# A change to a kernel

A Trainium2 kernel in raw Bass. Each change is traced through the code before it is run; then its result is given, and at the end why.

## The inputs

The reference program's inputs, by name, type and shape:

~~~text
x: float32 [100000, 32]
src: int32 [25000]
dst: int32 [25000]
edge_attr_10: float32 [25000, 10]
edge_attr_3: float32 [25000, 3]
edge_weight: float32 [25000]
L0_gnn_W1: float32 [10, 16]
L0_gnn_W2: float32 [16, 896]
L1_gnn_Wq: float32 [4, 32, 32]
L1_gnn_Wk: float32 [4, 32, 32]
L1_gnn_Wv: float32 [4, 32, 32]
L1_gnn_Wout: float32 [32, 32]
~~~

## The kernel

This version passes the check below. Parts that the changes do not touch are left out, as marked.

~~~python
import numpy as np
import concourse.bass as bass
from concourse import mybir
from contextlib import ExitStack
F32 = mybir.dt.float32
I32 = mybir.dt.int32
BF16 = mybir.dt.bfloat16
F16 = mybir.dt.float16
ALU = mybir.AluOpType
ACT = mybir.ActivationFunctionType
AX = mybir.AxisListType.X
P = 128
FEAT = 32
EMB = 10
HID = 16
MOUT = 8
HEADS = 4
EPS = 1e-5
TANH_GAIN = 1.593
PW_S = 0.17677669529663687
PW_V = 0.25
BIG = float(1 << 20)
FAR = 1.0e30
def build_gnn(nc, x, src, dst, attr10, attr3, weight, W1, W2, Wq, Wk, Wv, Wout, out):
    N = x.shape[0]
    E = src.shape[0]
    GA = 7
    T = -(-E // P)
    T = -(-T // (4 * GA)) * (4 * GA)
    TAIL = E - (P - 1) * T
    NG = T // GA
    SC = 4 * MOUT
    VU = 2 * MOUT
    OG = 3 * MOUT
    OUTS = 2 * OG
    ROW = FEAT + MOUT
    NR = 2 * GA
    SLOTS = 6
    UNITS = 5
    KU = SLOTS * VU
    TACT = 3
    NDV = GA - 1
    CH = 7
    NCH = UNITS * GA // CH
    RPP = N // P
    DR = -(-RPP // NG)
    ND = NG
    DLAST = RPP - (ND - 1) * DR
    DREM = N - P * RPP
    assert 0 < TAIL <= T and T % GA == 0 and 0 < DLAST < DR and DREM <= P and HEADS == 4
    assert N <= 4 * 25600 and UNITS * GA == CH * NCH
    HALF = T // 2
    CT = 14
    NCHUNK = T // CT
    PAIRS = CT // 2
    BTILES = 2 * CT
    NB = T // BTILES
    assert NB * BTILES == T and HALF <= P and 2 * T <= 512
    NONE_ROW = P * T
    rs = nc.dram_tensor("run_sums", [P * T + 1, FEAT], F32, kind="Internal").ap()
    src_cols = nc.dram_tensor("src_by_columns", [T, P], F32, kind="Internal").ap()
    ROUNDS1 = [n for n in range(1, NG) if n % 2 == 0][:12]
    D1 = len(ROUNDS1)
    slice_of_round = {n: d for d, n in enumerate(ROUNDS1)}
    GROUPS2 = [g for g in range(3, NG) if g % 3 != 2][:ND - D1]
    assert len(GROUPS2) == ND - D1
    slice_of_group = {g: D1 + i for i, g in enumerate(GROUPS2)}
    ctx = ExitStack()
    with ctx:
        def sb(name, shape, dt=F32):
            return ctx.enter_context(nc.sbuf_tensor(name, shape, dt))
        def pb(name, cols=512):
            return ctx.enter_context(nc.psum_tensor(name, [P, cols], F32))
        def sem(name):
            return ctx.enter_context(nc.semaphore(name))
        def part(area, at, *dims, parts=P):
            n = int(np.prod(dims))
            v = area[0:parts, at:at + n]
            names = "abcd"[:len(dims)]
            return v.rearrange(f"p ({' '.join(names)}) -> p {' '.join(names)}", **dict(zip(names, dims))) \
                if len(dims) > 1 else v
        idx_s = sb("src_index", [P, T], I32)
        idx_d = sb("dst_index", [P, T], I32)
        ridx = sb("sum_row_index", [P, T], I32)
        sidx = sb("scatter_index", [P, T], I32)
        fixidx = sb("fix_index", [P, 1], I32)
        rowidx = sb("first_row_index", [P, 1], I32)
        dstf = sb("dstf", [P, T])
        same = sb("same", [P, T + 1])
        same_far = sb("same_far", [P, T + 1])
        first_run = sb("first_run", [P, T])
        last_run = sb("last_run", [P, T])
        is_last = sb("is_last", [P, T])
        holds = sb("holds", [P, T])
        edge_i = sb("edge_i", [P, 2], I32)
        edge_f = sb("edge_f", [P, 2])
        crossing = sb("crossing", [P, 3, FEAT])
        first_dst = sb("first_dst", [P, 1])
        row_base = sb("row_base", [P, 1], I32)
        row_basef = sb("row_basef", [P, 2])
        xs = sb("x_rows", [P, T, 2, FEAT])
        run = sb("run", [P, T, FEAT])
        agg = sb("agg_or_stacks", [P, T * FEAT])
        h1d_area = sb("h1d_or_products", [P, T * FEAT])
        run_flat = run[:, :, :].rearrange("p t f -> p (t f)")
        aggr = part(agg, 0, T, FEAT)
        h1d = part(h1d_area, 0, T, FEAT)
        at = 0
        stack = part(agg, at, SLOTS * NR * ROW // 2).bitcast(BF16).rearrange("p (n s c) -> p n s c", s=SLOTS, c=VU)
        at += SLOTS * NR * ROW // 2
        stackT = [part(agg, at, UNITS * GA * P // 2, parts=KU).bitcast(BF16).rearrange("c (u e) -> c u e", e=P),
                  sb("stack_turned", [KU, UNITS * GA, P], BF16)]
        at += UNITS * GA * P // 2
        cen = part(agg, at, NR, FEAT)
        at += NR * FEAT
        sqr = part(agg, at, NR, FEAT)
        at += NR * FEAT
        hrow = part(agg, at, GA, UNITS, VU)
        at += NR * ROW
        rest = part(agg, at, UNITS * GA, VU)
        at += NR * ROW
        vprod = part(agg, at, GA, VU, 3)
        at += NR * MOUT * 3
        assert at <= T * FEAT
        hflat = hrow.rearrange("p t u c -> p (t u) c")
# ... lines 126 to 195 left out
        ust = sb("ust", [P, FEAT])
        stat = sb("stat", [P, 4, NR])
        stat_b = sb("stat_b", [P, 2, 4, GA])
        stat_d = sb("stat_d", [P, 4, T])
# ... lines 200 to 225 left out
        src_turned = part(run_flat, at, 2, P, parts=HALF)
        at += 2 * P
        v3 = part(run_flat, at, T, 3)
        at += 3 * T
        length2 = part(run_flat, at, T)
        at += T
        length = part(run_flat, at, T)
        at += T
        wqk = part(run_flat, at, 3, FEAT)
        at += 3 * FEAT
        wqkvT = part(run_flat, at, 3, P, parts=FEAT)
        at += 3 * P
        wout = part(run_flat, at, FEAT, parts=FEAT)
        at += FEAT
        gu = part(run_flat, at, 2, P, parts=FEAT)
        at += 2 * P
        assert at <= T * FEAT
        at = 0
        w2s = part(h1d_area, at, HID, OG, parts=SC)
        at += HID * OG
        w2d = part(h1d_area, at, HID, MOUT, parts=VU)
        at += HID * MOUT
        w2e = part(h1d_area, at, HID, MOUT, parts=VU)
        at += HID * MOUT
        w2v = part(h1d_area, at, HID, MOUT, parts=VU)
        at += HID * MOUT
        w2s_rest = part(h1d_area, at, HID, OG, parts=SC)
        at += HID * OG
        w2v_rest = part(h1d_area, at, HID, MOUT, parts=VU)
        at += HID * MOUT
        w2s_part = part(h1d_area, at, 3 * HID * OG // 2, parts=SC).bitcast(BF16).rearrange(
            "p (a j o) -> p a j o", a=3, o=OG)
        at += 3 * HID * OG // 2
        w2v_part = part(h1d_area, at, 3 * HID * MOUT // 2, parts=VU).bitcast(BF16).rearrange(
            "p (a j o) -> p a j o", a=3, o=MOUT)
        at += 3 * HID * MOUT // 2
        zero_row = part(h1d_area, at, FEAT, parts=1)
        at += FEAT
        assert at <= 2 * GA * HID * OG
        small = pb("small")
        turn = [pb("turnA"), pb("turnB")]
        tens = [pb("tens0", 1024), pb("tens1", 1024)]
        sums = pb("sums")
        outs = sums[:, 0:GA * OUTS].rearrange("p (t o) -> p t o", o=OUTS)
        parts_of = small[:, 384:384 + 2 * BTILES].rearrange("p (b t) -> p b t", b=2)
        s_pad = sem("edge_list_pads_set")
        s_padf = sem("feature_pads_set")
        s_dst = sem("dst_loaded")
        s_src = sem("src_loaded")
        s_prev = sem("dst_before_loaded")
        s_borders = sem("borders_loaded")
        s_feat = sem("edge_features_loaded")
        s_wz = sem("weight_buffers_zeroed")
        s_wl = sem("weights_loaded")
        s_w2p = sem("w2_parts_ready")
        s_w2 = sem("w2_stacks_loaded")
        s_wT = sem("attention_weights_turned")
        s_wTs = sem("turned_weights_on_sbuf")
        s_gps = sem("folded_weights_ready")
        s_gsb = sem("folded_weights_on_sbuf")
        s_gbd = sem("block_weights_loaded")
        s_flags = sem("partition_flags_ready")
        s_id0 = sem("identity_zeroed")
        s_id = sem("identity_ready")
        s_base = sem("row_bases_ready")
        s_vsq = sem("vector_norms_summed")
        s_vstd = sem("vector_norms_ready")
        s_cross = sem("crossing_flags_ready")
        s_crossT = sem("crossing_flags_turned")
        s_idx = sem("dst_index_ready")
        s_srcf = sem("src_as_floats")
        s_srcT = sem("src_turned")
        s_srcS = sem("turned_src_on_sbuf")
        s_srcD = sem("turned_src_in_dram")
        s_zero = sem("zero_row_ready")
        s_zeroD = sem("zero_row_in_dram")
        s_free0 = sem("prologue_buffers_free")
        s_gath = [sem(f"rows_gathered{g}") for g in range(NG)]
        s_cen = sem("centred")
        s_sq = sem("squared")
        s_pos = sem("positive_parts_ready")
        s_var = sem("variance_summed")
        s_std = sem("deviation_ready")
        s_h = sem("normalized_rows_ready")
        s_hi = sem("first_parts_ready")
        s_r1 = sem("first_rests_ready")
        s_mid = sem("second_parts_ready")
        s_lo = sem("stacks_ready")
        s_turn = sem("units_turned")
        s_turned = sem("turned_units_on_sbuf")
        s_tens = sem("tensor_product_ready")
        s_tfree = sem("tensor_product_read_by_vector")
        s_tact = sem("tensor_product_read_by_scalar")
        s_half = sem("first_tiles_halved")
        s_sumA = sem("first_tiles_summed")
        s_sumB = sem("outputs_summed")
        s_vmix = sem("outputs_read_by_vector")
        s_tanh = sem("gates_ready")
        s_same = sem("segment_flags_spread")
        s_run = sem("running_sums_ready")
        s_runc = sem("running_sums_kept")
        s_rs = sem("running_sums_in_dram")
        s_embT = sem("emb_turned")
        s_embS = sem("emb_on_sbuf")
        s_hps = sem("hidden_product_ready")
        s_hid = sem("hidden_ready")
        s_xl = [sem("dense_rows_loaded0"), sem("dense_rows_loaded1")]
        s_dcen = sem("dense_centred")
        s_dsq = sem("dense_squared")
        s_dvar = sem("dense_variance_summed")
        s_dstd = sem("dense_deviation_ready")
        s_ddone = sem("dense_rows_ready")
        s_dout = sem("dense_rows_stored")
        s_firsts = sem("first_run_sums_gathered")
        s_ends = sem("segment_ends_ready")
        s_endT = sem("segment_ends_turned")
        s_carT = sem("carries_scanned")
        s_car = sem("carries_ready")
        s_fix = sem("fix_rows_ready")
        s_fixd = sem("fix_rows_scattered")
        s_back = sem("running_sums_reloaded")
        s_vb = sem("src_spread")
        s_S = sem("steps_ready")
        s_diff = sem("differences_ready")
        s_cnt = sem("counts_ready")
        s_ridx = sem("sum_rows_found")
        s_dc = sem("dst_centred")
        s_dq = sem("dst_squared")
        s_dv = sem("dst_variance_summed")
        s_dd = sem("dst_deviation_ready")
        s_h1d = sem("dst_h_ready")
        s_bc = sem("src_centred")
        s_bq = sem("src_squared")
        s_bv = sem("src_variance_summed")
        s_bd = sem("src_deviation_ready")
        s_hdT = sem("dst_rows_turned")
        s_hdS = sem("turned_dst_rows_on_sbuf")
        s_q = sem("query_ready")
        s_qfree = sem("query_read")
        s_sm = sem("max_subtracted")
        s_e = sem("exponentials_ready")
        s_z = sem("weighted_rows_ready")
        s_zT = sem("weighted_rows_turned")
        s_zS = sem("turned_weighted_rows_on_sbuf")
        s_y = sem("edge_outputs_ready")
        s_yread = sem("edge_outputs_read")
        s_yflag = sem("output_flags_spread")
        s_yfree = sem("output_flags_used")
        s_orow = sem("output_rows_ready")
        s_osc = sem("output_rows_scattered")
        block = ctx.enter_context(nc.Block())
        def pieces_of(n):
            return ((0, 112), (112, n))
        def edge_loads(eng, dest, source, s):
            w = 1 if len(source.shape) == 1 else source.shape[1]
            flat = source if w == 1 else source.rearrange("e c -> (e c)")
            for a, b in pieces_of(P - 1):
                v = flat[a * T * w:b * T * w].rearrange("(p n) -> p n", p=b - a)
                eng.dma_start(dest[a:b, 0:T * w], v).then_inc(s, 16)
            v = flat[(P - 1) * T * w:E * w].rearrange("(p n) -> p n", p=1)
            eng.dma_start(dest[P - 1:P, 0:TAIL * w], v).then_inc(s, 16)
        def cols(ap, g, n=GA):
            return ap[:, g * n:(g + 1) * n]
        def spread(ap, axis, dims):
            full = [slice(None)] * (len(ap.shape) + 1)
            full[axis] = None
            return ap[tuple(full)].to_broadcast(dims)
        def tile_read(t):
            g, r = divmod(t, GA)
            if r == TACT:
                return None, g + 1
            return NDV * g + (r if r < TACT else r - 1) + 1, None
        N_LOADS = 2 * 3 + 2 + GA + 3 + 1
        N_STACKS = 3 * SLOTS
# ... lines 400 to 419 left out
            for place, which in enumerate((0, 0, 1, 1, 2, 0)):
                rows = slice(place * VU, (place + 1) * VU)
                for u in range(2):
                    sp.dma_start(w_s[rows, u, :, :], w2s_part[u * VU:(u + 1) * VU, which]).then_inc(s_w2, 16)
                sp.dma_start(w_v[rows, :, :], w2v_part[:, which]).then_inc(s_w2, 16)
            xrows = x[0:P * RPP, :].rearrange("(p r) f -> p (r f)", p=P)
            orows = out[0:P * RPP, :].rearrange("(p r) f -> p (r f)", p=P)
            def rows_of(d):
                return DLAST if d == ND - 1 else DR
            def load(d):
                n = rows_of(d)
                sp.dma_start(xin[:, d % 2, 0:n, :].rearrange("p r f -> p (r f)"),
                             xrows[:, d * DR * FEAT:(d * DR + n) * FEAT]).then_inc(s_xl[d % 2], 16)
                if d == ND - 1:
                    sp.dma_start(xin[0:DREM, d % 2, DLAST, :], x[P * RPP:N, :]).then_inc(s_xl[d % 2], 16)
            def store(d):
                n = rows_of(d)
                sp.wait_ge(s_ddone, d + 1)
                sp.dma_start(orows[:, d * DR * FEAT:(d * DR + n) * FEAT],
                             xin[:, d % 2, 0:n, :].rearrange("p r f -> p (r f)")).then_inc(s_dout, 16)
                if d == ND - 1:
                    sp.dma_start(out[P * RPP:N, :], xin[0:DREM, d % 2, DLAST, :]).then_inc(s_dout, 16)
            def reload(d):
                if d < ND:
                    sp.wait_ge(s_dout, 16 * (d - 1))
                    load(d)
            load(0)
            load(1)
            sp.wait_ge(s_zero, 1)
            sp.dma_start(rs[NONE_ROW:NONE_ROW + 1, :], zero_row).then_inc(s_zeroD, 16)
            sp.wait_ge(s_srcS, 1)
            for a in range(2):
                sp.dma_start(src_cols[a * HALF:(a + 1) * HALF, :], src_turned[:, a, :]).then_inc(s_srcD, 16)
            sp.wait_ge(s_srcD, 32)
            def spread_src(c):
                sp.dma_start(vb[:, :], src_cols[c * CT:(c + 1) * CT, :].rearrange("(o t) e -> o (t e)", o=1)
                             .to_broadcast([P, CT * P])).then_inc(s_vb, 16)
            spread_src(0)
            for g in range(NG):
                if g in slice_of_round:
                    d = slice_of_round[g]
                    store(d)
                    reload(d + 2)
                sp.wait_ge(s_runc, g + 1)
                sp.dma_start(cols(rs_rows, g), cols(run, g)).then_inc(s_rs, 16)
            chunk = 1
            for c in range(1, 5):
                sp.wait_ge(s_S, c)
                sp.wait_ge(s_diff, PAIRS * c)
                spread_src(c)
                if c == 1:
                    sp.wait_ge(s_fixd, 16)
                    sp.dma_start(run[:, :, :], rs_rows).then_inc(s_back, 16)
                chunk = c + 1
            for g in range(NG):
                if g in slice_of_group:
                    d = slice_of_group[g]
                    store(d)
                    reload(d + 2)
                if g % 2 == 1 and chunk < NCHUNK:
                    sp.wait_ge(s_S, chunk)
                    sp.wait_ge(s_diff, PAIRS * chunk)
                    spread_src(chunk)
                    chunk += 1
            assert chunk == NCHUNK
            sp.wait_ge(s_dout, 16 * (ND + 1))
        @block.gpsimd
        def _(pool):
            nc.gpsimd.memset(ident[:], 0.0).then_inc(s_id0, 1)
            nc.gpsimd.iota(row_base[:], [[0, 1]], base=0, channel_multiplier=T).then_inc(s_base, 1)
            pool.wait_ge(s_id0, 1)
            nc.gpsimd.affine_select(out=ident[:], in_=ident[:], compare_op=ALU.not_equal, fill=1.0, base=0,
                                    pattern=[[-1, P]], channel_multiplier=1).then_inc(s_id, 1)
            pool.wait_ge(s_id, 1)
            nc.gpsimd.tensor_copy(identb[:], ident[:]).then_inc(s_id, 1)
            pool.wait_ge(s_src, 16 * 3)
            pool.wait_ge(s_idx, 1)
            for t in range(T):
                for side, idx in enumerate((idx_s, idx_d)):
                    nc.gpsimd.indirect_dma_start(
                        xs[:, t, side, :], None, x, bass.IndirectOffsetOnAxis(ap=idx[:, t:t + 1], axis=0)
                    ).then_inc(s_gath[t // GA], 16)
            pool.wait_ge(s_rs, 16 * NG)
            nc.gpsimd.indirect_dma_start(
                ends[:, 1, :], None, rs, bass.IndirectOffsetOnAxis(ap=rowidx[:, 0:1], axis=0)
            ).then_inc(s_firsts, 16)
            pool.wait_ge(s_fix, 1)
            nc.gpsimd.indirect_dma_start(
                rs, bass.IndirectOffsetOnAxis(ap=rowidx[:, 0:1], axis=0), fixrow[:], None
            ).then_inc(s_fixd, 16)
            pool.wait_ge(s_fixd, 16)
            pool.wait_ge(s_zeroD, 16)
            for t in range(T):
                if t % BTILES == 0:
                    pool.wait_ge(s_ridx, t // BTILES + 1)
                nc.gpsimd.indirect_dma_start(
                    aggr[:, t, :], None, rs, bass.IndirectOffsetOnAxis(ap=ridx[:, t:t + 1], axis=0)
                ).then_inc(s_gath[t // GA], 16)
            pool.wait_ge(s_dout, 16 * (ND + 1))
            for t in range(T):
                if t % GA == 0:
                    pool.wait_ge(s_orow, t // GA + 1)
                nc.gpsimd.indirect_dma_start(
                    out, bass.IndirectOffsetOnAxis(ap=sidx[:, t:t + 1], axis=0), aggr[:, t, :], None,
                    bounds_check=N - 1, oob_is_err=False
                ).then_inc(s_osc, 16)
            pool.wait_ge(s_fix, 2)
            nc.gpsimd.indirect_dma_start(
                out, bass.IndirectOffsetOnAxis(ap=fixidx[:, 0:1], axis=0), fixrow[:], None,
                bounds_check=N - 1, oob_is_err=False
            ).then_inc(s_osc, 16)
            pool.wait_ge(s_osc, 16 * (T + 1))
        @block.scalar
        def _(act):
            act.wait_ge(s_wz, 1)
            loads = []
            def load(dest, source):
                act.dma_start(dest, source).then_inc(s_wl, 16)
                loads.append(1)
            w2_rows = W2.rearrange("j (i u w) -> i u j w", i=7, w=MOUT)
            WA_S, WB_S, WA_G, WB_G, WC, WD, WE = range(7)
            load(w2d, w2_rows[WD])
            load(w2e, w2_rows[WE])
            for rows, plan in ((slice(0, VU), (WA_S, WA_G, WC)), (slice(VU, SC), (WB_S, WB_G, WE))):
                for col, which in enumerate(plan):
                    load(w2s[rows, :, col * MOUT:(col + 1) * MOUT], w2_rows[which])
            for t in range(GA):
                load(w1bd[t * EMB:(t + 1) * EMB, t * HID:(t + 1) * HID], W1)
            for a, w in enumerate((Wq, Wk, Wv)):
                load(wqk[:, a, :], w.rearrange("h f o -> (h f) o"))
            load(wout, Wout)
            assert len(loads) == N_LOADS
            act.wait_ge(s_vsq, 1)
            nc.scalar.activation(length, length2, ACT.Sqrt).then_inc(s_vstd, 1)
            act.wait_ge(s_srcT, 1)
            nc.scalar.copy(src_turned, turn[1][0:HALF, 0:2 * P].rearrange("p (a e) -> p a e", a=2)).then_inc(s_srcS, 1)
            act.wait_ge(s_wT, 1)
            nc.scalar.copy(wqkvT, turn[0][0:FEAT, 0:3 * P].rearrange("p (a e) -> p a e", a=3)).then_inc(s_wTs, 1)
            act.wait_ge(s_gps, 1)
            nc.scalar.activation(gu[:, 0, :], sums[0:FEAT, 0:P], ACT.Copy, scale=float(FEAT) ** -0.5)
            nc.scalar.activation(gu[:, 1, :], sums[0:FEAT, P:2 * P], ACT.Copy,
                                 scale=1.0 / HEADS).then_inc(s_gsb, 1)
            act.wait_ge(s_gsb, 1)
            for t in range(4):
                rows = slice(t * FEAT, (t + 1) * FEAT)
                act.dma_start(gbd[rows, t, :], gu[:, 0, :]).then_inc(s_gbd, 16)
                act.dma_start(ust[rows, :], gu[:, 1, rows]).then_inc(s_gbd, 16)
            def square(n):
                act.wait_ge(s_cen, n + 1)
                nc.scalar.activation(sqr, cen, ACT.Square).then_inc(s_sq, 1)
                nc.scalar.activation(cen, cen, ACT.Relu).then_inc(s_pos, 1)
            def deviation(n):
                act.wait_ge(s_var, n + 1)
                nc.scalar.activation(stat[:, 2, :], stat[:, 1, :], ACT.Sqrt, bias=eps[:, 0:1],
                                     scale=1.0 / FEAT).then_inc(s_std, 1)
            def dense_square(d):
                act.wait_ge(s_dcen, d + 1)
                nc.scalar.activation(dsqr[:], dcen[:], ACT.Square).then_inc(s_dsq, 1)
            def dense_deviation(d):
                act.wait_ge(s_dvar, d + 1)
                nc.scalar.activation(dstat[:, 2, :], dstat[:, 1, :], ACT.Sqrt, bias=eps[:, 0:1],
                                     scale=1.0 / FEAT).then_inc(s_dstd, 1)
            def take_emb(n):
                act.wait_ge(s_embT, n + 1)
                nc.scalar.copy(embT[:], small[0:GA * EMB, 0:P]).then_inc(s_embS, 1)
            def hidden(n):
                act.wait_ge(s_hps, n + 1)
                if n > 1:
                    act.wait_ge(s_tfree, NDV * (n - 1))
                nc.scalar.activation(hid[:, n % 2].rearrange("p t j -> p (t j)"), small[:, P:P + GA * HID], ACT.Relu,
                                     scale=2.0 ** 0.5 / (4 * EMB ** 0.5)).then_inc(s_hid, 1)
            def first_parts(n):
                act.wait_ge(s_h, n + 1)
                nc.scalar.copy(stack[:, :, 0:SLOTS:2, :], spread(hflat, 2, [P, UNITS * GA, 3, VU])).then_inc(s_hi, 1)
            def second_parts(n):
                act.wait_ge(s_r1, n + 1)
                nc.scalar.copy(stack[:, :, 1:4:2, :], spread(rest, 2, [P, UNITS * GA, 2, VU])).then_inc(s_mid, 1)
            def turned(n, chunks):
                for c in chunks:
                    q = n * NCH + c
                    act.wait_ge(s_turn, q + 1)
                    nc.scalar.copy(stackT[n % 2][:, c * CH:(c + 1) * CH, :].rearrange("c u e -> c (u e)"),
                                   turn[q % 2][0:KU, :].bitcast(BF16)[:, 0:CH * P]).then_inc(s_turned, 1)
            def multiply(g):
                m = g * GA + TACT
                act.wait_ge(s_tens, m + 1)
                if g > 0:
                    act.wait_ge(s_sumB, g)
                bank = tens[m % 2][:, :].rearrange("p (a c) -> p a c", a=2)
                for j in range(HID):
                    last = nc.scalar.activation(prod[:, 2 * TACT:2 * TACT + 2, j, :], bank[:, :, j * OG:(j + 1) * OG],
                                                ACT.Copy, scale=hid[:, g % 2, TACT, j:j + 1])
                last.then_inc(s_tact, 1)
            def flags(g):
                if g > 1:
                    act.wait_ge(s_run, g - 1)
                nc.scalar.copy(sameT[:, g % 2, :, 1:], cols(same, g)[:, None, :].to_broadcast([P, FEAT, GA])
                               ).then_inc(s_same, 1)
            def gates(g):
                act.wait_ge(s_vmix, g + 1)
                nc.scalar.activation(gate[:, 0], outs[:, :, 0:VU], ACT.Tanh).then_inc(s_tanh, 1)
            def keep_run(g):
                act.wait_ge(s_run, g + 1)
                nc.scalar.copy(cols(run, g), runT[:, g % 2, :, 1:].rearrange("p f t -> p t f")).then_inc(s_runc, 1)
# ... lines 624 to 687 left out
            def dst_square(half):
                act.wait_ge(s_dc, half + 1)
                nc.scalar.activation(cols(run, half, T // 2), cols(h1d, half, T // 2), ACT.Square).then_inc(s_dq, 1)
            def dst_deviation(half):
                act.wait_ge(s_dv, half + 1)
                nc.scalar.activation(cols(stat_d[:, 2, :], half, T // 2), cols(stat_d[:, 1, :], half, T // 2),
                                     ACT.Sqrt, bias=eps[:, 0:1], scale=1.0 / FEAT).then_inc(s_dd, 1)
# ... lines 695 to 697 left out
            def src_square(g):
                act.wait_ge(s_bc, g + 1)
                nc.scalar.activation(q1s[:, g % 2], c1s[:, g % 2], ACT.Square).then_inc(s_bq, 1)
            def src_deviation(g):
                act.wait_ge(s_bv, g + 1)
                nc.scalar.activation(stat_b[:, g % 2, 2, :], stat_b[:, g % 2, 1, :], ACT.Sqrt, bias=eps[:, 0:1],
                                     scale=1.0 / FEAT).then_inc(s_bd, 1)
            def take_turned(g):
                act.wait_ge(s_hdT, g + 1)
                if g > 1:
                    act.wait_ge(s_q, g - 1)
                nc.scalar.copy(rowsT[:, g % 2, 0, :], turn[0][:, 0:P])
                nc.scalar.copy(rowsT[0:3 * FEAT, g % 2, 1, :], turn[0][0:3 * FEAT, P:2 * P]).then_inc(s_hdS, 1)
# ... lines 711 to 728 left out
            def take_weighted(g):
                act.wait_ge(s_zT, g + 1)
                if g > 1:
                    act.wait_ge(s_y, g - 1)
                nc.scalar.copy(zT[:, g % 2, 0:4, :].rearrange("c t e -> c (t e)"), tens[g % 2][:, 0:4 * P])
                nc.scalar.copy(zT[:, g % 2, 4:GA, :].rearrange("c t e -> c (t e)"), tens[g % 2][:, 4 * P:GA * P]
                               ).then_inc(s_zS, 1)
            def output_flags(g):
                act.wait_ge(s_yfree, g + 1)
                nc.scalar.copy(yflagT[:, g % 2, :, 1:], cols(same, g)[:, None, :].to_broadcast([P, FEAT, GA])
                               ).then_inc(s_yflag, 1)
# ... lines 740 to 769 left out
            def turn_emb(n):
                if n > 0:
                    pe.wait_ge(s_embS, n)
                nc.tensor.transpose(small[0:GA * EMB, 0:P], cols(emb, n).rearrange("p t c -> p (t c)"), ident[:]
                                    ).then_inc(s_embT, 1)
            def hidden_product(n):
                pe.wait_ge(s_embS, n + 1)
                if n > 0:
                    pe.wait_ge(s_hid, n)
                nc.tensor.matmul(small[:, P:P + GA * HID], embT[:], w1bd[:], start=True, stop=True).then_inc(s_hps, 1)
# ... lines 780 to 808 left out
            def sum_tiles(a, b, first, end, terms):
                for j in range(first, end):
                    mm = nc.tensor.matmul(sums[:, a * OUTS:b * OUTS].rearrange("p (c o) -> p c o", o=OG), ident[:],
                                          prod[:, 2 * a:2 * b, j, :], start=(j == 0), stop=(j == terms - 1))
                return mm
            def sum_first(g):
                pe.wait_ge(s_half, g + 1)
                if g > 0:
                    pe.wait_ge(s_tanh, g)
                    pe.wait_ge(s_vmix, g)
                sum_tiles(0, TACT, 0, HID // 2, HID // 2).then_inc(s_sumA, 1)
            def sum_rest(g, half):
                if half == 0:
                    pe.wait_ge(s_tfree, NDV * (g + 1))
                    pe.wait_ge(s_tact, g + 1)
                mm = sum_tiles(TACT, GA, half * HID // 2, (half + 1) * HID // 2, HID)
                if half == 1:
                    mm.then_inc(s_sumB, 1)
# ... lines 827 to 871 left out
            def cross(n, done):
                pe.wait_ge(s_ends, done + 1)
                if done == 0:
                    pe.wait_ge(s_firsts, 16)
                nc.tensor.transpose(small[0:n, 0:P], ends[:, 0, 0:n], ident[:])
                nc.tensor.transpose(small[0:n, P:2 * P], ends[:, 1, 0:n], ident[:]).then_inc(s_endT, 1)
                pe.wait_ge(s_carT, done + 1)
                nc.tensor.transpose(small[:, 2 * P:2 * P + n], carryT[0:n, 0, :], ident[0:n, 0:n])
                nc.tensor.transpose(small[:, 2 * P + FEAT:2 * P + FEAT + n], carryT[0:n, 1, :],
                                    ident[0:n, 0:n]).then_inc(s_car, 1)
# ... lines 882 to 887 left out
            def turn_rows(g):
                if g == 0:
                    pe.wait_ge(s_h1d, 1)
                if g == NG // 2:
                    pe.wait_ge(s_h1d, 2)
                if g > 0:
                    pe.wait_ge(s_hdS, g)
                rows = cols(h1d, g).rearrange("p t f -> p (t f)")
                nc.tensor.transpose(turn[0][:, 0:P], rows[:, 0:P], ident[:])
                nc.tensor.transpose(turn[0][0:3 * FEAT, P:2 * P], rows[:, P:], ident[:]).then_inc(s_hdT, 1)
            def query(g):
                pe.wait_ge(s_hdS, g + 1)
                if g > 1:
                    pe.wait_ge(s_qfree, g - 1)
                nc.tensor.matmul(tens[g % 2][:, 0:4 * P], rowsT[:, g % 2, 0, :],
                                 gbd[:, :, :].rearrange("p t e -> p (t e)"), start=True, stop=True)
                nc.tensor.matmul(tens[g % 2][:, 4 * P:GA * P], rowsT[0:3 * FEAT, g % 2, 1, :],
                                 gbd[0:3 * FEAT, 0:3, :].rearrange("p t e -> p (t e)"),
                                 start=True, stop=True).then_inc(s_q, 1)
# ... lines 907 to 918 left out
            def turn_weighted(g):
                pe.wait_ge(s_z, g + 1)
                if g > 1:
                    pe.wait_ge(s_zS, g - 1)
                else:
                    pe.wait_ge(s_qfree, NG)
                for t in range(GA):
                    mm = nc.tensor.transpose(tens[g % 2][:, t * P:(t + 1) * P], zbuf[:, g % 2, t, :], ident[:])
                mm.then_inc(s_zT, 1)
            def outputs(g):
                pe.wait_ge(s_zS, g + 1)
                if g > 1:
                    pe.wait_ge(s_yread, g - 1)
                for t in range(GA):
                    mm = nc.tensor.matmul(turn[g % 2][:, t * FEAT:(t + 1) * FEAT], zT[:, g % 2, t, :], ust[:],
                                          start=True, stop=True)
                mm.then_inc(s_y, 1)
# ... lines 936 to 942 left out
        def _(dve):
# ... lines 944 to 964 left out
            v.memset(keepT[:], 0.0)
            v.memset(endT[:], 0.0)
            v.memset(runT, 0.0)
            v.memset(sameT[:], 0.0)
            v.memset(wscale[0:SC], 1.5 ** 0.5 * PW_V)
            v.drain()
            v.memset(wscale[0:VU], PW_V)
            dve.wait_ge(s_src, 16 * 3)
            v.tensor_copy(srcf, idx_s[:])
            v.drain().then_inc(s_srcf, 1)
            v.tensor_scalar(bias_q[:], srcf, -64.0, -6.0, ALU.mult, ALU.add)
            dve.wait_ge(s_feat, 16 * 9)
            v.tensor_tensor(v3, unit, unit, ALU.mult)
            v.tensor_scalar(wn, wn, TANH_GAIN, None, ALU.mult)
            v.drain()
            v.tensor_reduce(length2, v3, AX, ALU.add).then_inc(s_vsq, 1)
            v.tensor_tensor(same[:, 1:T], dstf[:, 1:T], dstf[:, 0:T - 1], ALU.is_equal)
            v.tensor_scalar(first_run[:], dstf[:], dstf[:, 0:1], None, ALU.is_equal)
            v.tensor_scalar(last_run[:], dstf[:], dstf[:, T - 1:T], None, ALU.is_equal)
            dve.wait_ge(s_borders, 16 * 3)
            v.tensor_copy(edge_f[:], edge_i[:])
            v.drain()
            v.tensor_copy(holds[:, 0:T - 1], same[:, 1:T])
            v.memset(holds[:, T - 1:T], 1.0)
            v.tensor_scalar(is_last[:], same[:, 1:T + 1], -1.0, 1.0, ALU.mult, ALU.add)
            v.tensor_tensor(crossing[:, 0, 0:1], edge_f[:, 0:1], dstf[:, 0:1], ALU.is_equal)
            v.tensor_tensor(crossing[:, 1, 0:1], dstf[:, T - 1:T], edge_f[:, 1:2], ALU.is_equal)
            v.drain()
            v.tensor_copy(crossing[:, 2, :], first_run[:, T - 1:T].to_broadcast([P, FEAT]))
            v.tensor_copy(crossing[:, 0, 1:FEAT], crossing[:, 0, 0:1].to_broadcast([P, FEAT - 1]))
            v.tensor_copy(crossing[:, 1, 1:FEAT], crossing[:, 1, 0:1].to_broadcast([P, FEAT - 1])).then_inc(s_cross, 1)
            goes_on = same_far
            v.tensor_copy(goes_on[:, 0:T - 1], same[:, 1:T])
            v.drain()
            v.tensor_copy(goes_on[:, T - 1:T], crossing[:, 1, 0:1])
            v.drain()
            v.tensor_tensor(goes_on[:, 0:T], goes_on[:, 0:T], first_run[:], ALU.max)
            v.tensor_tensor(fixrow[:, 0:1], crossing[:, 1, 0:1], crossing[:, 2, 0:1], ALU.mult)
            v.drain()
            v.scalar_tensor_tensor(sidx[:], goes_on[:, 0:T], BIG, dstf[:], ALU.mult, ALU.add)
            v.scalar_tensor_tensor(fixidx[:], fixrow[:, 0:1], BIG, dstf[:, 0:1], ALU.mult, ALU.add)
            dve.wait_ge(s_base, 1)
            v.tensor_copy(row_basef[:, 0:1], row_base[:])
            v.tensor_reduce(row_basef[:, 1:2], first_run[:], AX, ALU.add)
            v.drain()
            v.scalar_tensor_tensor(rowidx[:], row_basef[:, 0:1], -1.0, row_basef[:, 1:2], ALU.add, ALU.add)
            dve.wait_ge(s_crossT, 1)
            v.tensor_copy(flagT[:], small[0:FEAT, 0:3 * P].rearrange("p (a e) -> p a e", a=3))
            v.drain()
            v.tensor_tensor(keepT[:, 0, 1:P], flagT[:, 0, 1:P], flagT[:, 2, 0:P - 1], ALU.mult)
            v.tensor_tensor(keepT[:, 1, 0:P - 1], flagT[:, 1, 0:P - 1], flagT[:, 2, 1:P], ALU.mult)
            v.drain()
            for a in range(2):
                v.tensor_scalar(farT[:, a, :], flagT[:, a, :], FAR, -FAR, ALU.mult, ALU.add)
                v.tensor_scalar(farT[:, 2 + a, :], keepT[:, a, :], FAR, -FAR, ALU.mult, ALU.add)
            v.drain().then_inc(s_flags, 1)
            dve.wait_ge(s_vstd, 1)
            v.reciprocal(length2, length)
            v.drain()
            v.tensor_tensor(unit, unit, spread(length2, 2, [P, T, 3]), ALU.mult)
            dve.wait_ge(s_wl, 16 * N_LOADS)
            v.tensor_scalar(w2s[:, :, 0:2 * MOUT], w2s[:, :, 0:2 * MOUT], PW_S, None, ALU.mult)
            v.tensor_scalar(w2s[:, :, 2 * MOUT:], w2s[:, :, 2 * MOUT:], wscale[0:SC, 0:1], None, ALU.mult)
            v.tensor_scalar(w2d, w2d, PW_V * 3.0 ** -0.5, None, ALU.mult)
            v.drain()
            v.scalar_tensor_tensor(w2v, w2e, -PW_V * 6.0 ** -0.5, w2d, ALU.mult, ALU.add)
            v.drain()
            for which in range(3):
                for whole, left, parts in ((w2s, w2s_rest, w2s_part), (w2v, w2v_rest, w2v_part)):
                    v.tensor_copy(parts[:, which], whole if which == 0 else left)
                v.drain()
                for whole, left, parts in ((w2s, w2s_rest, w2s_part), (w2v, w2v_rest, w2v_part)):
                    if which < 2:
                        v.tensor_tensor(left, whole if which == 0 else left, parts[:, which], ALU.subtract)
                v.drain()
            v.drain().then_inc(s_w2p, 1)
            def row_sums(n):
                dve.wait_ge(s_gath[n], 16 * NR)
                v.tensor_reduce(stat[:, 0, :], cols(xs, n).rearrange("p t s f -> p (t s) f"), AX, ALU.add)
            def centre(n):
                v.scalar_tensor_tensor(cen, cols(xs, n).rearrange("p t s f -> p (t s) f"), float(FEAT),
                                       spread(stat[:, 0, :], 2, [P, NR, FEAT]), ALU.mult, ALU.subtract
                                       ).then_inc(s_cen, 1)
            def variance(n):
                dve.wait_ge(s_sq, n + 1)
                v.tensor_reduce(stat[:, 1, :], sqr, AX, ALU.add).then_inc(s_var, 1)
            def normalize(n):
                dve.wait_ge(s_std, n + 1)
                v.reciprocal(stat[:, 3, :], stat[:, 2, :])
                v.drain()
                dve.wait_ge(s_pos, n + 1)
                ends_of = cen.rearrange("p (t s) f -> p t s f", s=2)
                scale_of = stat[:, 3, :].rearrange("p (t s) -> p t s", s=2)
                v.tensor_tensor(hrow[:, :, 0, :].rearrange("p t (s u) -> p t s u", s=2), ends_of[:, :, :, 0:MOUT],
                                spread(scale_of, 3, [P, GA, 2, MOUT]), ALU.mult)
                for s in range(2):
                    v.tensor_tensor(hrow[:, :, 1:4, s * MOUT:(s + 1) * MOUT].rearrange("p t k u -> p t u k"),
                                    ends_of[:, :, s, MOUT:].rearrange("p t (u k) -> p t u k", k=3),
                                    scale_of[:, :, s][:, :, None, None].to_broadcast([P, GA, MOUT, 3]), ALU.mult)
                v.drain()
                v.tensor_tensor(vprod, hrow[:, :, 1:4, :].rearrange("p t k c -> p t c k"),
                                spread(cols(unit, n), 2, [P, GA, VU, 3]), ALU.mult)
                v.drain()
                v.tensor_reduce(hrow[:, :, 4, :], vprod, AX, ALU.add).then_inc(s_h, 1)
            def first_rest(n):
                dve.wait_ge(s_hi, n + 1)
                v.tensor_tensor(rest, hflat, stack[:, :, 0, :], ALU.subtract).then_inc(s_r1, 1)
            def third_part(n):
                dve.wait_ge(s_mid, n + 1)
                v.tensor_tensor(stack[:, :, SLOTS - 1, :], rest, stack[:, :, 1, :], ALU.subtract).then_inc(s_lo, 1)
            def halve(g):
                v.drain()
                v.tensor_tensor(prod[:, 0:2 * TACT, 0:HID // 2, :], prod[:, 0:2 * TACT, 0:HID // 2, :],
                                prod[:, 0:2 * TACT, HID // 2:, :], ALU.add).then_inc(s_half, 1)
            def multiply(g, t):
                m = g * GA + t
                dve.wait_ge(s_tens, m + 1)
                if g > 0 and t == 0:
                    dve.wait_ge(s_sumA, g)
                if t == 0:
                    dve.wait_ge(s_hid, g + 1)
                v.tensor_tensor(
                    prod[:, 2 * t:2 * t + 2],
                    tens[m % 2][:, :].rearrange("p (a c) -> p a c", a=2)[:, :, 0:HID * OG].rearrange(
                        "p a (j o) -> p a j o", o=OG),
                    hid[:, g % 2, t, :][:, None, :, None].to_broadcast([P, 2, HID, OG]), ALU.mult).then_inc(s_tfree, 1)
            def dense_sums(d):
                turns = d // 2 + 1 + (1 if d == ND - 1 else 0)
                dve.wait_ge(s_xl[d % 2], 16 * turns)
                v.tensor_reduce(dstat[:, 0, :], xin[:, d % 2], AX, ALU.add)
            def dense_centre(d):
                v.scalar_tensor_tensor(dcen[:], xin[:, d % 2], float(FEAT), spread(dstat[:, 0, :], 2, [P, DR, FEAT]),
                                       ALU.mult, ALU.subtract).then_inc(s_dcen, 1)
            def dense_variance(d):
                dve.wait_ge(s_dsq, d + 1)
                v.tensor_reduce(dstat[:, 1, :], dsqr[:], AX, ALU.add).then_inc(s_dvar, 1)
            def dense_scale(d):
                dve.wait_ge(s_dstd, d + 1)
                v.reciprocal(dstat[:, 3, :], dstat[:, 2, :])
                v.drain()
                v.scalar_tensor_tensor(dcen[:], dcen[:], 0.0, spread(dstat[:, 3, :], 2, [P, DR, FEAT]),
                                       ALU.max, ALU.mult)
            def dense_add(d):
                v.drain()
                v.tensor_tensor(xin[:, d % 2], xin[:, d % 2], dcen[:], ALU.add).then_inc(s_ddone, 1)
            row_sums(0)
            v.drain()
            centre(0)
            dve.wait_ge(s_prev, 32)
            v.tensor_scalar(dpart, dstf[:], float(N), None, ALU.min)
            v.tensor_copy(dstep, dprev_i)
            v.tensor_copy(first_dst[:], dstf[:, 0:1])
            v.drain()
            v.memset(first_dst[0:1, :], -1.0)
            v.tensor_tensor(dstep, dpart, dstep, ALU.subtract)
# ... lines 1120 to 1145 left out
            def outputs(g):
                dve.wait_ge(s_sumB, g + 1)
                v.tensor_tensor(vmix[:], spread(outs[:, :, VU:OG], 3, [P, GA, MOUT, 3]),
                                spread(cols(unit, g), 2, [P, GA, MOUT, 3]), ALU.mult)
                v.tensor_copy(msgT[:, :, 0:1], runT[:, 1 - g % 2, :, GA:])
                v.drain()
                v.tensor_tensor(vmix[:], vmix[:], outs[:, :, OG:].rearrange("p t (k w) -> p t w k", k=3), ALU.add
                                ).then_inc(s_vmix, 1)
# ... lines 1154 to 1211 left out
            def search_steps(c):
                dve.wait_ge(s_vb, 16 * (c + 1))
                if c > 0:
                    dve.wait_ge(s_diff, PAIRS * c)
                v.tensor_scalar(steps[:], vb[:], first_dst[:, 0:1], None, ALU.is_ge).then_inc(s_S, 1)
            def decode(b):
                dve.wait_ge(s_cnt, 2 * PAIRS * (b + 1))
                above, parts = cols(greater, b, BTILES), parts_of[:, b % 2]
                v.tensor_copy(found_i[:], above)
                v.drain()
                v.tensor_copy(found_f[:, 0], found_i[:])
                v.drain()
                v.tensor_tensor(found_f[:, 1], above, found_f[:, 0], ALU.subtract)
                v.scalar_tensor_tensor(found_f[:, 0], parts, float(T), found_f[:, 0], ALU.mult, ALU.subtract)
                v.drain()
                v.tensor_scalar(found_f[:, 1], found_f[:, 1], 0.00124, None, ALU.is_gt)
                v.drain()
                v.scalar_tensor_tensor(found_f[:, 0], found_f[:, 0], float(-1 - NONE_ROW), found_f[:, 1], ALU.add, ALU.mult)
                v.drain()
                v.tensor_scalar(cols(ridx, b, BTILES), found_f[:, 0], float(NONE_ROW), None, ALU.add).then_inc(s_ridx, 1)
            def cross(n, done, far):
                v.drain().then_inc(s_ends, 1)
                dve.wait_ge(s_endT, done + 1)
                if far:
                    v.memset(endT[0:n, 0, 0:1], -FAR)
                    v.memset(endT[0:n, 1, P - 1:P], -FAR)
                f0, f1 = (farT[0:n, 0], farT[0:n, 1]) if far else (flagT[0:n, 0], flagT[0:n, 1])
                k0, k1 = (farT[0:n, 2], farT[0:n, 3]) if far else (keepT[0:n, 0], keepT[0:n, 1])
                op = ALU.add if far else ALU.mult
                v.tensor_tensor(endT[0:n, 0, 1:P], f0[:, 1:P], small[0:n, 0:P - 1], op)
                v.tensor_tensor(endT[0:n, 1, 0:P - 1], f1[:, 0:P - 1], small[0:n, P + 1:2 * P], op)
                v.drain()
                init = -FAR if far else 0.0
                op1 = ALU.max if far else ALU.add
                v.tensor_tensor_scan(carryT[0:n, 0, :], k0, endT[0:n, 0, :], init, op, op1)
                v.tensor_tensor_scan(carryT[0:n, 1, ::-1], k1[:, ::-1], endT[0:n, 1, ::-1], init, op, op1)
                v.drain().then_inc(s_carT, 1)
                dve.wait_ge(s_car, done + 1)
                v.tensor_copy(carry[:, :, 0:n], small[:, 2 * P:2 * P + 2 * FEAT].rearrange(
                    "p (a n) -> p a n", a=2)[:, :, 0:n])
                if far:
                    v.memset(endT[0:n, 0, 0:1], 0.0)
                    v.memset(endT[0:n, 1, P - 1:P], 0.0)
                v.drain()
            search_steps(0)
            v.drain()
            v.tensor_copy(ends[:, 0, :], runT[:, (NG - 1) % 2, :, GA])
            cross(FEAT, 0, False)
            v.tensor_tensor(fixrow[:], ends[:, 1, :], carry[:, 0, :], ALU.add).then_inc(s_fix, 1)
            search_steps(1)
            v.tensor_scalar(same_far[:], same[:], FAR, -FAR, ALU.mult, ALU.add)
            decode(0)
            search_steps(2)
            search_steps(3)
            dve.wait_ge(s_back, 16)
            v.tensor_tensor(run[:, :, :], run[:, :, :], spread(is_last[:], 2, [P, T, FEAT]), ALU.mult)
            v.drain()
            for f in range(FEAT):
                v.tensor_tensor_scan(run[:, ::-1, f], holds[:, ::-1], run[:, ::-1, f], carry[:, 1, f:f + 1],
                                     ALU.mult, ALU.add)
            decode(1)
            x1d = xs[:, :, 1, :]
            H = T // 2
            for half in range(2):
                v.tensor_tensor(cols(x1d, half, H), cols(x1d, half, H), cols(run, half, H), ALU.add)
            v.drain()
            for half in range(2):
                v.tensor_reduce(cols(stat_d[:, 0, :], half, H), cols(x1d, half, H), AX, ALU.add)
                v.drain()
                v.scalar_tensor_tensor(cols(h1d, half, H), cols(x1d, half, H), float(FEAT),
                                       spread(cols(stat_d[:, 0, :], half, H), 2, [P, H, FEAT]),
                                       ALU.mult, ALU.subtract).then_inc(s_dc, 1)
            for half in range(2):
                dve.wait_ge(s_dq, half + 1)
                v.tensor_reduce(cols(stat_d[:, 1, :], half, H), cols(run, half, H), AX, ALU.add).then_inc(s_dv, 1)
            def dst_h(half):
                dve.wait_ge(s_dd, half + 1)
                v.reciprocal(cols(stat_d[:, 3, :], half, H), cols(stat_d[:, 2, :], half, H))
                v.drain()
                v.scalar_tensor_tensor(cols(h1d, half, H), cols(h1d, half, H), 0.0,
                                       spread(cols(stat_d[:, 3, :], half, H), 2, [P, H, FEAT]), ALU.max, ALU.mult
                                       ).then_inc(s_h1d, 1)
            dst_h(0)
            def source_rows(g):
                dve.wait_ge(s_gath[g], 16 * (NR + GA))
                b = g % 2
                v.tensor_tensor(cols(aggr, g), cols(aggr, g), cols(xs, g)[:, :, 0, :], ALU.add)
                v.drain()
                v.tensor_reduce(stat_b[:, b, 0, :], cols(aggr, g), AX, ALU.add)
                v.drain()
                v.scalar_tensor_tensor(c1s[:, b], cols(aggr, g), float(FEAT),
                                       spread(stat_b[:, b, 0, :], 2, [P, GA, FEAT]), ALU.mult,
                                       ALU.subtract).then_inc(s_bc, 1)
            chunk = 4
            source_rows(0)
            dst_h(1)
            for g in range(NG):
                b = g % 2
                d = slice_of_group.get(g)
                if d is not None:
                    dense_sums(d)
                    v.drain()
                    dense_centre(d)
                dve.wait_ge(s_bq, g + 1)
                v.tensor_reduce(stat_b[:, b, 1, :], q1s[:, b], AX, ALU.add).then_inc(s_bv, 1)
                if d is not None:
                    dense_variance(d)
                if g + 1 < NG:
                    source_rows(g + 1)
                dve.wait_ge(s_bd, g + 1)
                v.reciprocal(stat_b[:, b, 3, :], stat_b[:, b, 2, :])
                v.drain()
                v.scalar_tensor_tensor(cols(aggr, g), c1s[:, b], 0.0, spread(stat_b[:, b, 3, :], 2, [P, GA, FEAT]),
                                       ALU.max, ALU.mult)
                if d is not None:
                    dense_scale(d)
                v.drain()
                dve.wait_ge(s_q, g + 1)
                v.tensor_tensor(hprod, tens[b][:, 0:GA * P].rearrange("p (t h f) -> p t h f", t=GA, h=HEADS),
                                spread(cols(aggr, g), 2, [P, GA, HEADS, FEAT]), ALU.mult).then_inc(s_qfree, 1)
                if d is not None:
                    dense_add(d)
                v.drain()
                v.tensor_reduce(cols(score.rearrange("p h t -> p t h"), g), hprod, AX, ALU.add)
                if g % 2 == 1 and chunk < NCHUNK:
                    search_steps(chunk)
                    if chunk % 2 == 1:
                        decode(chunk // 2)
                    chunk += 1
            assert chunk == NCHUNK
            v.drain()
            v.tensor_scalar(first_far, first_run[:], FAR, -FAR, ALU.mult, ALU.add)
            v.tensor_scalar(last_far, last_run[:], FAR, -FAR, ALU.mult, ALU.add)
            for h in range(HEADS):
                v.tensor_tensor_scan(seg_f[:, h, :], same_far[:, 0:T], score[:, h, :], -FAR, ALU.add, ALU.max)
                v.tensor_tensor_scan(seg_b[:, h, ::-1], same_far[:, T:0:-1], score[:, h, ::-1], -FAR, ALU.add,
                                     ALU.max)
            v.drain()
            v.tensor_copy(ends[:, 0, 0:HEADS], seg_f[:, :, T - 1])
            v.tensor_copy(ends[:, 1, 0:HEADS], seg_b[:, :, 0])
            v.tensor_tensor(seg_m, seg_f, seg_b, ALU.max)
            cross(HEADS, 1, True)
            for a, far_at in ((0, first_far), (1, last_far)):
                for h in range(HEADS):
                    v.scalar_tensor_tensor(seg_m[:, h, :], far_at, carry[:, a, h:h + 1], seg_m[:, h, :], ALU.add, ALU.max)
                v.drain()
            v.tensor_tensor(seg_b, score, seg_m, ALU.subtract).then_inc(s_sm, 1)
            v.memset(yrunT, 0.0)
            v.memset(yflagT[:], 0.0)
            v.memset(yfirst, 0.0)
            v.drain().then_inc(s_yfree, 2)
            dve.wait_ge(s_e, 1)
            v.memset(seg_b[:, :, T - 1:T], 0.0)
            for h in range(HEADS):
                v.tensor_tensor_scan(seg_f[:, h, :], same[:, 0:T], seg_m[:, h, :], 0.0, ALU.mult, ALU.add)
                v.tensor_tensor_scan(seg_b[:, h, T - 2::-1], seg_m[:, h, T - 1:0:-1], same[:, T - 1:0:-1], 0.0,
                                     ALU.add, ALU.mult)
            v.drain()
            v.tensor_copy(ends[:, 0, 0:HEADS], seg_f[:, :, T - 1])
            v.tensor_tensor(ends[:, 1, 0:HEADS], seg_b[:, :, 0], seg_m[:, :, 0], ALU.add)
            v.drain()
            v.tensor_tensor(seg_b, seg_b, seg_f, ALU.add)
# ... lines 1374 to 1420 left out
_INS = ['x', 'src', 'dst', 'edge_attr_10', 'edge_attr_3', 'edge_weight', 'L0_gnn_W1', 'L0_gnn_W2',
        'L1_gnn_Wq', 'L1_gnn_Wk', 'L1_gnn_Wv', 'L1_gnn_Wout']
def kernel(**inputs):
# ... lines 1424 to 1429 left out
    for name in _INS:
        a = _np.ascontiguousarray(inputs[name])
        arrays[f"in_{name}"] = a
        args.append(nc.dram_tensor(f"in_{name}", a.shape, _mybir.dt.from_np(a.dtype), kind="ExternalInput").ap())
    shape = arrays["in_x"].shape
    args.append(nc.dram_tensor("out_dram", shape, _mybir.dt.float32, kind="ExternalOutput").ap())
# ... lines 1436 to 1438 left out
~~~

## The check

Each version is built for the chip and then run in the instruction-level simulator with its race detector on. The run must end, and the outputs must be finite and agree with the reference within bounds. A version can fail by a data race, a semaphore race, a deadlock, NaN or inf, wrong values, a read of memory that it has not written, or a refusal by the build. The simulator fills memory that was never written with NaN and refuses most reads of bytes that still belong to an earlier tile.

## Change 1, to the kernel above

~~~diff
--- before.py
+++ after.py
@@ -35,6 +35,8 @@
     OUTS = 2 * OG
     ROW = FEAT + MOUT
     NR = 2 * GA
+    AHEAD = 2
+    TS = 8
     SLOTS = 6
     UNITS = 5
     KU = SLOTS * VU
@@ -300,7 +302,8 @@
         s_zero = sem("zero_row_ready")
         s_zeroD = sem("zero_row_in_dram")
         s_free0 = sem("prologue_buffers_free")
-        s_gath = [sem(f"rows_gathered{g}") for g in range(NG)]
+        s_tile = [sem(f"tile_gathered{i}") for i in range(TS)]
+        s_gath = [sem(f"sums_gathered{g}") for g in range(NG)]
         s_cen = sem("centred")
         s_sq = sem("squared")
         s_pos = sem("positive_parts_ready")
@@ -495,10 +498,12 @@
             pool.wait_ge(s_src, 16 * 3)
             pool.wait_ge(s_idx, 1)
             for t in range(T):
+                if t >= AHEAD:
+                    pool.wait_ge(s_tile[(t - AHEAD) % TS], 32 * ((t - AHEAD) // TS + 1))
                 for side, idx in enumerate((idx_s, idx_d)):
                     nc.gpsimd.indirect_dma_start(
                         xs[:, t, side, :], None, x, bass.IndirectOffsetOnAxis(ap=idx[:, t:t + 1], axis=0)
-                    ).then_inc(s_gath[t // GA], 16)
+                    ).then_inc(s_tile[t % TS], 16)
             pool.wait_ge(s_rs, 16 * NG)
             nc.gpsimd.indirect_dma_start(
                 ends[:, 1, :], None, rs, bass.IndirectOffsetOnAxis(ap=rowidx[:, 0:1], axis=0)
@@ -1039,7 +1044,8 @@
                 v.drain()
             v.drain().then_inc(s_w2p, 1)
             def row_sums(n):
-                dve.wait_ge(s_gath[n], 16 * NR)
+                for t in range(n * GA + GA - AHEAD, n * GA + GA):
+                    dve.wait_ge(s_tile[t % TS], 32 * (t // TS + 1))
                 v.tensor_reduce(stat[:, 0, :], cols(xs, n).rearrange("p t s f -> p (t s) f"), AX, ALU.add)
             def centre(n):
                 v.scalar_tensor_tensor(cen, cols(xs, n).rearrange("p t s f -> p (t s) f"), float(FEAT),
@@ -1293,7 +1299,7 @@
                                        ).then_inc(s_h1d, 1)
             dst_h(0)
             def source_rows(g):
-                dve.wait_ge(s_gath[g], 16 * (NR + GA))
+                dve.wait_ge(s_gath[g], 16 * GA)
                 b = g % 2
                 v.tensor_tensor(cols(aggr, g), cols(aggr, g), cols(xs, g)[:, :, 0, :], ALU.add)
                 v.drain()
~~~

### Trace

1. The diff, hunk by hunk.
   - Constants `AHEAD = 2` and `TS = 8` are added.
   - `s_gath` keeps one semaphore per group, with a new label. Eight semaphores `s_tile[0..7]` join it.
   - GpSimd first gather loop: from t = 2 each trip waits for tile t-2. Both gathers of a tile raise `s_tile[t % TS]` instead of `s_gath[t // GA]`.
   - Vector `row_sums(n)`: one wait on `s_gath[n]` for 16*NR becomes two waits, on the last two tiles of group n.
   - Vector `source_rows(g)`: the threshold falls from 16*(NR + GA) to 16*GA.
   - No buffer, bank, shape or index operand changes.

2. Semaphore supply. The printed list holds 105 single semaphores (the two of `s_xl` included) plus NG for `s_gath`. `HALF <= P` and `2 * T <= 512` keep T at or below 256, and T is a multiple of 28, so T <= 252 and NG <= 36. With eight more the sum is at most 149. The Trainium skill gives 256 per NeuronCore (overview page), of which some are reserved, so the eight likely fit.

3. GpSimd loop by hand.
   - t = 0: two gathers, `s_tile[0]` heads for 32. t = 1: the same on `s_tile[1]`.
   - t = 2: wait `s_tile[0] >= 32*(0//8+1) = 32`, then gathers on `s_tile[2]`.
   - t = 8: wait on tile 6, `s_tile[6] >= 32`; gathers take `s_tile[0]` from 32 to 64.
   - t = 10: wait on tile 8, `s_tile[0] >= 32*(8//8+1) = 64`.
   - t = 101: wait on tile 99, 99 % 8 = 3 and 99 // 8 = 12, so `s_tile[3] >= 416`. Tiles 3, 11, ..., 99 are 13 tiles, 13*32 = 416.
   - The last trip, T-1, waits on T-3; tiles T-2 and T-1 are left for the Vector engine to wait on.
   Every threshold equals the total of all increments issued on that semaphore up to the named tile, so none is unreachable.

4. Can a wait be met by the wrong increments? Two DMAs share one semaphore, and the Trainium skill's DMA page warns that in-flight DMAs sharing a semaphore can fill a partial count. Here the pair of tile t is waited on at the full 32 per tile, so both must be complete. The danger would be tile t+8 adding counts while tile t is still short. Tile t+8 is issued after the wait made at trip t+2, which required `s_tile[t % 8] >= 32*(t//8+1)`. For t = 0 that is 32 seen at trip 2, and tile 8 comes six trips later. So the first 32*(k+1) counts always come from the same k+1 tiles, in every schedule. The semaphores rotate so that neighbouring in-flight tiles (t-1 and t) never share one.

5. What if the Vector engine arrives late? For n = 0 it may find `s_tile[5]` at 64 because tile 13 has landed already. The wait is a greater-or-equal on a count that only rises, and passing at 64 still implies that the first 32 came from tile 5. No clear of these semaphores appears. Nor does the late arrival block GpSimd, which waits on its own gathers and not on the Vector engine.

6. Does `row_sums(n)` cover all seven tiles? `for t in range(n * GA + GA - AHEAD, n * GA + GA)`:
   - n = 0: tiles 5 and 6, `s_tile[5] >= 32`, `s_tile[6] >= 32`.
   - n = 1: tiles 12 and 13, `s_tile[4] >= 64`, `s_tile[5] >= 64`.
   - n = 14: tiles 103 and 104, `s_tile[7] >= 416`, `s_tile[0] >= 448`.
   - n = NG-1: tiles T-2 and T-1, exactly the two that GpSimd itself never waits on.
   Tiles 7n to 7n+4 have no direct wait. Is queue order being taken for completion order? The DMA page denies completion order between DMAs of one queue. But the order here comes from semaphores: tile 7n+6 was issued after `pool.wait_ge` saw tile 7n+4 complete, tile 7n+5 after tile 7n+3, and each earlier trip waited likewise. So at the moment `s_tile` of tile 7n+6 reaches its count, tiles up to 7n+4 have landed. With tiles 7n+5 and 7n+6 waited on directly, the seven `cols(xs, n)` slices are all ordered before `tensor_reduce`. The look-back of two and the two direct waits use the same constant, so no tile falls between them.

7. `source_rows(g)`. After the change `s_gath[g]` is raised only by the second gather loop, `s_gath[t // GA], 16`, which gives GA = 7 DMAs and 112 in all. `16 * GA` = 112 is the full count, so `cols(aggr, g)` has landed wholly. Had the threshold stayed at 16*21 = 336 the kernel would hang; it was lowered. It also reads `cols(xs, g)[:, :, 0, :]`, previously guarded by the same wait. That guard is now the Vector engine's earlier `row_sums(g)` wait on the same in-order queue. The calls for n above 0 stand in lines left out, which also cannot be searched for another waiter on `s_gath`; nothing is guessed there.

8. Later writes of `xs`. `x1d` is updated in place after the rounds. The printed chain also orders this: GpSimd reaches the `ends` gather after `s_rs`, and the Vector engine's own round waits have passed tiles T-2 and T-1. Side 0 is not written there.

9. Deadlock. GpSimd waits `s_src`, `s_idx`, then its own DMA counts; those DMAs need no further instruction to finish. The indices come from `idx_s` and `idx_d`, ready before the loop. The new waits therefore cannot close a cycle with the Vector, Scalar or SP streams; they only pace the gathers. `s_rs` is waited on after the entire loop is issued, so all tiles that `row_sums` needs are issued.

10. Names and operands. `s_tile`, `AHEAD` and `TS` are defined before use; inside `row_sums` the variable `t` is local. The indirect gathers stay on GpSimd, as the DMA page assigns them, with unchanged operands. Whether the left-out lines rebind `TS` cannot be seen.

11. Weighing. The riskiest access is the read of tiles 7n to 7n+4 without a wait of their own. It is closed by `pool.wait_ge(s_tile[(t - AHEAD) % TS], ...)` before tile 7n+6 is issued. The semaphore reuse is closed by the same line, eight tiles against a look-back of two. No fault is found in the printed lines; what remains is an unseen waiter or a detector stricter than the ordering. The forecast is that the version will pass.

Verdict before the run: it passes the check (chance of passing: 88 in 100).

### Result

The version passed the check. It also gave the right result on a Trainium2 chip.

## Why change 1 passed

A near version failed with a semaphore race:

~~~text
SemaphoreRace: Pool (I-336) waits for semaphore $132 rows_gathered0 >= 16, which can be met by Pool (I-324) (incremented it to 16) and also by Pool (I-333) (incremented it to 64): on hardware the wait may pass after either.
~~~

From that version to this one:

~~~diff
--- before.py
+++ after.py
@@ -36,5 +36,6 @@
     ROW = FEAT + MOUT
     NR = 2 * GA
-    AHEAD = 4
+    AHEAD = 2
+    TS = 8
     SLOTS = 6
     UNITS = 5
@@ -302,5 +303,6 @@
         s_zeroD = sem("zero_row_in_dram")
         s_free0 = sem("prologue_buffers_free")
-        s_gath = [sem(f"rows_gathered{g}") for g in range(NG)]
+        s_tile = [sem(f"tile_gathered{i}") for i in range(TS)]
+        s_gath = [sem(f"sums_gathered{g}") for g in range(NG)]
         s_cen = sem("centred")
         s_sq = sem("squared")
@@ -496,14 +498,11 @@
             pool.wait_ge(s_src, 16 * 3)
             pool.wait_ge(s_idx, 1)
-            def in_flight(call):
-                if call >= AHEAD:
-                    g, n = divmod(call - AHEAD, NR)
-                    pool.wait_ge(s_gath[g], 16 * (n + 1))
             for t in range(T):
+                if t >= AHEAD:
+                    pool.wait_ge(s_tile[(t - AHEAD) % TS], 32 * ((t - AHEAD) // TS + 1))
                 for side, idx in enumerate((idx_s, idx_d)):
-                    in_flight(2 * t + side)
                     nc.gpsimd.indirect_dma_start(
                         xs[:, t, side, :], None, x, bass.IndirectOffsetOnAxis(ap=idx[:, t:t + 1], axis=0)
-                    ).then_inc(s_gath[t // GA], 16)
+                    ).then_inc(s_tile[t % TS], 16)
             pool.wait_ge(s_rs, 16 * NG)
             nc.gpsimd.indirect_dma_start(
@@ -1046,5 +1045,6 @@
             v.drain().then_inc(s_w2p, 1)
             def row_sums(n):
-                dve.wait_ge(s_gath[n], 16 * NR)
+                for t in range(n * GA + GA - AHEAD, n * GA + GA):
+                    dve.wait_ge(s_tile[t % TS], 32 * (t // TS + 1))
                 v.tensor_reduce(stat[:, 0, :], cols(xs, n).rearrange("p t s f -> p (t s) f"), AX, ALU.add)
             def centre(n):
@@ -1300,5 +1300,5 @@
             dst_h(0)
             def source_rows(g):
-                dve.wait_ge(s_gath[g], 16 * (NR + GA))
+                dve.wait_ge(s_gath[g], 16 * GA)
                 b = g % 2
                 v.tensor_tensor(cols(aggr, g), cols(aggr, g), cols(xs, g)[:, :, 0, :], ALU.add)
~~~

The riskiest place is the read in `row_sums(n)`. It waits directly on only the last two of seven tiles; tiles 7n to 7n+4 are covered by the pacing wait in the gather loop: `pool.wait_ge(s_tile[(t - AHEAD) % TS], 32 * ((t - AHEAD) // TS + 1))`. Tile 7n+6 is issued only after tile 7n+4 has landed, and the earlier trips waited likewise.

The wait holds because its threshold is the sum of every increment issued by then on that semaphore. At trip 2, `s_tile[0]` has only tile 0's two gathers, 32 in all. Tile 8 raises it again, but is issued six trips later.

The near version waited for `16 * (n + 1)` on a group semaphore with four gathers in flight. Its first wait, I-336, asked for 16 when 64 could be outstanding. The message names I-324, reaching 16, and I-333, reaching 64. Either can meet the wait, so it does not prove that call 0 landed. The message states the ambiguity rule, and the Trainium skill's DMA page agrees that DMAs in flight on one semaphore can fill each other's count. That version's `row_sums` still waited for `16 * NR`, 224, the group's full count, so the likely harm was loose pacing; the message shows no wrong data, and no chip run of it is shown.

The trace in hindsight. Steps 4 and 6 decided it: the first fixes which tiles can fill each count, the second shows that the pacing covers the five tiles without a direct wait. Recounted: 13 tiles from 3 to 99 give 416; tiles 103 and 104 need `s_tile[7]` at 416 and `s_tile[0]` at 448; 105 + 36 + 8 = 149. Steps 7, 8 and 10 leaned on left-out lines: the later `row_sums` calls, the Vector engine's round waits and a possible rebinding of `TS`. The pass settles for the simulator that none of these breaks it, and that the race detector accepts the pacing order. The run on the chip gave the right result too.

To carry over. When DMAs in flight share a semaphore, check that each wait asks for the sum of all increments issued on it by then, or that any increment beyond that sum is ordered after the wait or after the increments that make up the sum, as for the Vector engine's late waits in `row_sums`; where a reader waits only on the last tiles, check that the issuing loop's own waits cover the earlier ones.
